# A change to a kernel

A Trainium2 kernel in raw Bass. Each change is traced through the code before it is run; then its result is given, and at the end why.

## The inputs

From the reference program:

~~~python
kernel_name = 'mk_gps_d2_gnn_r8_1a3e74'
~~~

The reference program's inputs, by name, type and shape:

~~~text
x: float32 [6250, 256]
src: int32 [200000]
dst: int32 [200000]
edge_weight: float32 [200000]
L0_gnn_Wq: float32 [256, 25]
L0_gnn_bq: float32 [25]
L0_gnn_Wk: float32 [256, 25]
L0_gnn_bk: float32 [25]
L0_mix_Wqkv: float32 [768, 256]
L0_mix_ln1_g: float32 [256]
L0_mix_ln1_b: float32 [256]
L0_mix_W1: float32 [256, 256]
L0_mix_b1: float32 [256]
L0_mix_W2: float32 [256, 256]
L0_mix_b2: float32 [256]
L0_mix_ln2_g: float32 [256]
L0_mix_ln2_b: float32 [256]
L0_ffn_attention_mask: float32 [8, 1, 1, 512]
L0_ffn_wr: float32 [256, 1]
L0_ffn_br: float32 [1]
L0_ffn_w1: float32 [256, 1024]
L0_ffn_b1: float32 [1024]
L0_ffn_w2: float32 [1024, 256]
L0_ffn_b2: float32 [256]
L1_gnn_W: float32 [256, 256]
L1_gnn_b: float32 [256]
L1_mix_Wq: float32 [256, 256]
L1_mix_Wk: float32 [256, 256]
L1_mix_Wv: float32 [256, 256]
L1_mix_Wm: float32 [256, 256]
L1_mix_W1: float32 [512, 512]
L1_mix_W2: float32 [512, 256]
L1_mix_g1: float32 [256]
L1_mix_b1: float32 [256]
L1_mix_g2: float32 [256]
L1_mix_b2: float32 [256]
L1_ffn_Wr: float32 [256, 8]
L1_ffn_br: float32 [8]
L1_ffn_W1: float32 [8, 256, 512]
L1_ffn_b1: float32 [8, 512]
L1_ffn_W2: float32 [8, 512, 256]
L1_ffn_b2: float32 [8, 256]
L1_ffn_gamma: float32 [256]
L1_ffn_beta: float32 [256]
~~~

## The kernel

This version passes the check below. Parts that the changes do not touch are left out, as marked.

~~~python
import concourse.bass as bass
from concourse import mybir
from contextlib import ExitStack
import numpy as np
F32 = mybir.dt.float32
I32 = mybir.dt.int32
BF16 = mybir.dt.bfloat16
U16 = mybir.dt.uint16
ALU = mybir.AluOpType
ACT = mybir.ActivationFunctionType
AX = mybir.AxisListType
P = 128
N, D, E = 6250, 256, 200000
KF = D // P
B = 125
# ... lines 16 to 19 left out
SUB = 4
G = P * SUB
NG = -(-E // G)
EP = NG * G
EC = EP // P
NS = NG + NB - 1
RING = 8
# ... lines 27 to 74 left out
def gps_kernel(nc, A, out):
# ... lines 76 to 93 left out
    def pb(c, name, shape=(P, 512), dt=F32):
        return c.enter_context(nc.psum_tensor(name, list(shape), dt))
# ... lines 96 to 104 left out
    with ctx:
# ... lines 106 to 121 left out
        X = sb(ctx, "X", [B, NB, D])
        room = sb(ctx, "room", [P, NB, D])
        U = room[0:B, :, :]
# ... lines 125 to 141 left out
        def own_room(p, n, after=False):
# ... lines 143 to 193 left out
        def sort_edges():
            names = ("dst", "src")
            with ExitStack() as c:
# ... lines 197 to 223 left out
                ps = [pb(c, f"head_ps_{n}") for n in names]
                ps2 = [pb(c, f"head_ps2_{n}") for n in names]
                ps3 = [pb(c, f"head_ps3_{n}") for n in names]
                psF = pb(c, "head_psF")
# ... lines 228 to 233 left out
                with nc.Block() as block:
# ... lines 235 to 282 left out
                    def _(dve):
# ... lines 284 to 316 left out
                        def bounds(which):
                            dve.wait_ge(cum_done[which], 1)
                            st(dve.tensor_scalar(bndi[:, :], ps2[which][0:NB, 0:1], 1.0 / G, 0.5 - 0.5 / G, ALU.mult, ALU.add))
# ... lines 320 to 505 left out
        def turn_rows(pe, psT, src, k):
            for f in range(KF):
                for b in range(CH):
                    at = (f * CH + b) * B
                    last = pe.transpose(psT[:, at:at + B], src(k, b)[:, f * P:(f + 1) * P], ident[0:B, 0:B])
# ... lines 511 to 515 left out
        def kv_sums(pe, psA, k_sb, v_sb, k):
            for f in range(KF):
                for b in range(CH):
                    last = pe.matmul(psA[:, f * (P + 1):(f + 1) * (P + 1)], k_sb[:, b, f * P:(f + 1) * P], v_sb[:, b * KF + f, :],
                                     start=(k == 0 and b == 0 and f == 0), stop=(k == NC - 1 and b == CH - 1 and f == KF - 1))
            return last
        def kv_blocks(dve, kvd, psA):
            for f in range(KF):
                for h in range(HH):
                    r, at = slice(h * HD, (h + 1) * HD), f * (P + 1)
                    dve.tensor_copy(kvd[r, f, h * HD:(h + 1) * HD], psA[r, at + h * HD:at + (h + 1) * HD])
                    last = dve.tensor_copy(kvd[r, f, P + h:P + h + 1], psA[r, at + P:at + P + 1])
# ... lines 528 to 554 left out
        def first_layer(edge, turns, batches):
            with ExitStack() as c:
# ... lines 557 to 575 left out
                bank = [pb(c, f"a_bank{i}") for i in range(8)]
                psT, psK, psV, psQ, psKT, psA = bank[0:6]
                psR, psM, psT2, psH, psY = bank[1], bank[2:4], bank[4], bank[6], [bank[7], bank[5]]
                psB = bank[6]
# ... lines 580 to 583 left out
                setup, turned, xT_done, k_mm, v_mm, qk_mm, a_mm, low_done, e_done, v_done, qk_done, k_done = (
                    sem("a_" + x) for x in ("setup", "turned", "xT", "k_mm", "v_mm", "qk_mm", "a_mm", "low", "e", "v", "qk", "k"))
# ... lines 586 to 591 left out
                with nc.Block() as block:
# ... lines 593 to 606 left out
                    def _(pe):
                        def turn(k):
                            pe.wait_ge(xT_done, k)
                            turn_rows(pe, psT, xn_rows, k).then_inc(turned, 1)
                        def sums(k):
                            pe.wait_ge(k_done, k + 1)
                            pe.wait_ge(v_done, k + 1)
                            kv_sums(pe, psA, k_sb[:, k % 2, :, :], v_sb[:, k % 2, :, :], k).then_inc(a_mm, 1)
                        pe.wait_ge(loaded, n_loads)
                        pe.wait_ge(setup, 3)
                        for j in range(KF):
                            for f in range(KF):
                                last = pe.matmul(psB[:, j:j + 1], w1[:, f, j * P:(j + 1) * P], o1[:, f:f + 1], start=(f == 0), stop=(f == KF - 1))
# ... lines 620 to 622 left out
                        for k in range(NC):
# ... lines 624 to 636 left out
                            pe.wait_ge(qk_done, 3 * k)
# ... lines 638 to 652 left out
                        turn_rows(pe, psT, xn_rows, 0).then_inc(turned, 1)
                        pe.wait_ge(rows_free, 1)
                        for t in range(NC + 1):
# ... lines 656 to 663 left out
                            if t + 1 < NC:
                                turn_rows(pe, psT, xn_rows, t + 1).then_inc(turned, 1)
# ... lines 666 to 699 left out
                    def _(act):
# ... lines 701 to 720 left out
                        act.wait_ge(turned, 1)
                        act.activation(xT[:, :, :].rearrange("p f t -> p (f t)"), psT[:, 0:KF * TOK], ACT.Copy).then_inc(xT_done, 1)
# ... lines 723 to 726 left out
                        for k in range(NC):
# ... lines 728 to 740 left out
                            if k + 1 < NC:
                                act.wait_ge(turned, k + 2)
                                act.activation(xT[:, :, :].rearrange("p f t -> p (f t)"), psT[:, 0:KF * TOK], ACT.Copy).then_inc(xT_done, 1)
                            q = psQ[0:B, 0:64 * CH].rearrange("p (b n) -> p b n", b=CH)
                            act.activation(q_all[:, k * CH:(k + 1) * CH, :], q[:, :, 0:SMALL], ACT.Tanh).then_inc(qk_done, 1)
                            act.activation(k_all[:, k * CH:(k + 1) * CH, :], q[:, :, SMALL:2 * SMALL], ACT.Copy).then_inc(qk_done, 1)
                            act.activation(edge["kT"][:, k * CH:(k + 1) * CH, :], psKT[:, 0:TOK].rearrange("p (b n) -> p b n", b=CH),
                                           ACT.Identity, bias=bk[:, 0:1]).then_inc(qk_done, 1)
                        act.wait_ge(qk_done, 3 * NC)
                        act.dma_start(rows(table0)[:, :, D:D + SMALL], q_all[:, :, :]).then_inc(stored, 16)
                        spill(len(batches) - 1)
                        act.wait_ge(turned, NC + 1)
                        act.wait_ge(qk_mm, NC)
                        act.activation(xT[:, :, :].rearrange("p f t -> p (f t)"), psT[:, 0:KF * TOK], ACT.Copy).then_inc(xT_done, 1)
                        act.wait_ge(rows_free, 1)
                        for t in range(NC + 1):
# ... lines 757 to 762 left out
                            if t + 1 < NC:
                                act.wait_ge(turned, NC + t + 2)
                                act.activation(xT[:, :, :].rearrange("p f t -> p (f t)"), psT[:, 0:KF * TOK], ACT.Copy).then_inc(xT_done, 1)
# ... lines 766 to 781 left out
                    def _(dve):
# ... lines 783 to 802 left out
                        st.mark(dve.tensor_tensor(b1[:, :], b1[:, :], psB[:, 0:KF], ALU.add))
# ... lines 804 to 823 left out
                        st(kv_blocks(dve, kvd, psA))
                        dve.wait_ge(qk_done, 3 * NC)
# ... lines 826 to 876 left out
        def second_layer(edge_l, turns, batches):
            BITS = 16
            with ExitStack() as c:
# ... lines 880 to 940 left out
                bank = [pb(c, f"b_bank{i}") for i in range(8)]
                psT = bank[0]
                psH, psY = bank[1:3], bank[3]
                ps = bank[4]
                psK, psV, psW, psA = bank[5], bank[6], bank[7], bank[4]
# ... lines 946 to 948 left out
                turned, xT_done, h_mm, h_done, y_mm, fin, norm_x, xn_done, pos_own, pos_done, stored = (
                    sem("b_" + x) for x in ("turned", "xT", "h_mm", "h", "y_mm", "fin", "norm_x", "xn", "pos_own", "positions", "stored"))
# ... lines 951 to 965 left out
                with nc.Block() as block:
# ... lines 967 to 981 left out
                    def _(pe):
# ... lines 983 to 990 left out
                        turn_rows(pe, psT, xn_rows, 0).then_inc(turned, 1)
# ... lines 992 to 999 left out
                        for k in range(NC):
# ... lines 1001 to 1007 left out
                            if k + 1 < NC:
                                turn_rows(pe, psT, xn_rows, k + 1).then_inc(turned, 1)
# ... lines 1010 to 1019 left out
                        def sums(k):
                            pe.wait_ge(k_done, k + 1)
                            pe.wait_ge(v_done, k + 1)
                            kv_sums(pe, psA, k_sb[:, k % 2, :, :], v_sb[:, k % 2, :, :], k).then_inc(a_mm, 1)
                        pe.wait_ge(xT_done, NC)
                        pe.wait_ge(xn_done, 1)
                        turn_rows(pe, psT, xn_rows, 0).then_inc(turned, 1)
                        for k in range(NC):
# ... lines 1028 to 1035 left out
                            if k + 1 < NC:
                                pe.wait_ge(xn_done, k + 2)
                                turn_rows(pe, psT, xn_rows, k + 1).then_inc(turned, 1)
# ... lines 1039 to 1043 left out
                        turn_rows(pe, psT, xn_rows, 0).then_inc(turned, 1)
                        for t in range(NC + 2):
# ... lines 1046 to 1053 left out
                            if t >= 2:
# ... lines 1055 to 1058 left out
                                turn_rows(pe, psT, lambda k, b: mrow[:, b, :], t).then_inc(turned3, 1)
                            if 1 <= t <= NC:
# ... lines 1061 to 1065 left out
                                turn_rows(pe, psT, lambda k, b: u[:, b, :], t).then_inc(turned2, 1)
# ... lines 1067 to 1086 left out
                            if t + 1 < NC:
                                if t:
                                    pe.wait_ge(uT_done, t)
                                turn_rows(pe, psT, xn_rows, t + 1).then_inc(turned, 1)
# ... lines 1091 to 1109 left out
                    def _(act):
# ... lines 1111 to 1129 left out
                        act.wait_ge(turned, 1)
                        act.wait_ge(sel_done, 1)
                        act.activation(flat(xT), psT[:, 0:KF * TOK], ACT.Copy).then_inc(xT_done, 1)
                        for k in range(NC):
# ... lines 1134 to 1138 left out
                            if k + 1 < NC:
                                act.wait_ge(turned, k + 2)
                                act.activation(flat(xT), psT[:, 0:KF * TOK], ACT.Copy).then_inc(xT_done, 1)
# ... lines 1142 to 1145 left out
                        act.wait_ge(turned, NC + 1)
                        act.wait_ge(h_mm, 8 * NC)
                        act.activation(flat(xT), psT[:, 0:KF * TOK], ACT.Copy).then_inc(xT_done, 1)
                        normed_rows(NC - 1)
                        for k in range(NC):
# ... lines 1151 to 1163 left out
                            if k + 1 < NC:
                                act.wait_ge(turned, NC + k + 2)
                                act.activation(flat(xT), psT[:, 0:KF * TOK], ACT.Copy).then_inc(xT_done, 1)
# ... lines 1167 to 1169 left out
                        act.wait_ge(turned, 2 * NC + 1)
                        act.activation(flat(xR[:, 0, :, :]), psT[:, 0:KF * TOK], ACT.Copy).then_inc(xT_done, 1)
                        for t in range(NC + 2):
# ... lines 1173 to 1185 left out
                            if t >= 2:
                                act.wait_ge(turned3, t - 1)
                                act.wait_ge(r_mm, 2 * (t - 2))
                                act.activation(flat(mT), psT[:, 0:KF * TOK], ACT.Copy).then_inc(mT_done, 1)
                            if 1 <= t <= NC:
                                act.wait_ge(turned2, t)
                                act.wait_ge(g_mm, t - 1)
                                act.activation(flat(uT), psT[:, 0:KF * TOK], ACT.Copy).then_inc(uT_done, 1)
# ... lines 1194 to 1204 left out
                            if t + 1 < NC:
                                act.wait_ge(turned, 2 * NC + t + 2)
                                if t >= 3:
                                    act.wait_ge(r_mm, 2 * (t - 2))
                                act.activation(flat(xR[:, (t + 1) % 4, :, :]), psT[:, 0:KF * TOK], ACT.Copy).then_inc(xT_done, 1)
# ... lines 1210 to 1212 left out
                    def _(dve):
# ... lines 1214 to 1336 left out
                        st(kv_blocks(dve, kvd, psA))
# ... lines 1338 to 1410 left out
        def transposed(c, name, srcs):
# ... lines 1412 to 1414 left out
            psT = [pb(c, f"{name}_psT{i}") for i in range(n_src)]
            staged, turned, xT_done = (sem(name + x) for x in ("_staged", "_turned", "_xT"))
            def stage_rows(act, k):
                for i, src in enumerate(srcs):
                    act.wait_ge(turned, k)
                    act.activation(stage[:, i, :, :], src[0:B, bass.ds(k * CH, CH), :], ACT.Copy).then_inc(staged, 1)
            def turn(pe, k):
                pe.wait_ge(staged, k * n_src + n_src)
                for i in range(n_src):
                    for f in range(KF):
                        for b in range(CH):
                            at = (f * CH + b) * B
                            last = pe.transpose(psT[i][:, at:at + B], stage[:, i, b, f * P:(f + 1) * P], ident[0:B, 0:B])
                last.then_inc(turned, 1)
# ... lines 1429 to 1439 left out
            def act_chunks(act, rest):
                def chunk(k, end):
                    act.wait_ge(turned, k + 1)
                    for i in range(n_src):
                        act.activation(xT[:, i * KF:(i + 1) * KF, :].rearrange("p f t -> p (f t)"),
                                       psT[i][:, 0:KF * TOK], ACT.Copy).then_inc(xT_done, 1)
# ... lines 1446 to 1453 left out
        def mlp(name, srcs, experts, width, func, per, final, setup, extra, store):
            nk, nf = KF * len(srcs), width // P
            with ExitStack() as c:
# ... lines 1457 to 1463 left out
                psH = [pb(c, f"{name}_psH{i}") for i in range(2)]
                psY = [pb(c, f"{name}_psY{e}") for e in range(len(experts))]
# ... lines 1466 to 1531 left out
        def edge_walk(name, which, table, width, rec_t, rec_free):
# ... lines 1533 to 1538 left out
            group_ready = [sem(f"{name}_group{s}") for s in range(RING)]
            rec_ready = [sem(f"{name}_rec{s}") for s in range(RING)]
            got = [pool_dma_sem(f"{name}_got{s}") for s in range(RING)]
            arrived, used, settled = (sem(f"{name}_{x}") for x in ("arrived", "used", "settled"))
            def each_group(eng, body):
                for s in range(RING):
                    body(0, s)
                with loop(eng, T - 1) as u:
                    for s in range(RING):
                        body(u + 1, s)
                for s in range(NG - T * RING):
                    body(T, s)
            def load_records(eng, g, dst, ready):
                eng.dma_start(dst.rearrange("p s w -> p (s w)"),
                              rec_v[bass.ds(g, 1), :, :].rearrange("g p w -> (g p) w")).then_inc(ready, 16)
            def sp_part(sp):
                def arrive(t, s):
                    sp.wait_ge(got[s], t * (16 * SUB) + 16 * SUB)
                    sp.sem_inc(arrived, 1)
                def body(t, s):
                    load_records(sp, t * RING + s, rec_g[:, s, :, :], group_ready[s])
                    if near(t, s, -LAG):
                        arrive(*near(t, s, -LAG))
                each_group(sp, body)
                for g in range(NG - LAG, NG):
                    arrive(g // RING, g % RING)
            def pool_part(pool):
                def body(t, s):
                    pool.wait_ge(group_ready[s], t * 16 + 16)
                    if not (isinstance(t, int) and t == 0):
                        n = pool.value_load(first_step[which][0:1, bass.ds((t - 1) * RING + s + 1, 1)], min_val=1, max_val=NS)
                        pool.wait_ge(used, n)
                    settle(pool, cell[0:1, 0:1], settled, t * RING + s)
                    for j in range(SUB):
                        pool.indirect_dma_start(out=rows_t[:, s, j, :], out_offset=None, in_=table,
                                                in_offset=bass.IndirectOffsetOnAxis(ap=rec_g[:, s, j, 1:2].bitcast(I32), axis=0)).then_inc(got[s], 16)
                each_group(pool, body)
            def group_of(eng, x):
                return eng.value_load(step_grp[which][0:1, bass.ds(x, 1)], min_val=0, max_val=NG - 1)
            def step_records(act, t, s):
                g = group_of(act, step(t, s))
                act.wait_ge(rec_free[s], t)
                load_records(act, g, rec_t[:, s, :, :], rec_ready[s])
            def slot_of(g):
                return bass.ds(g % RING, 1)
            return rows_t, rec_ready, arrived, used, sp_part, pool_part, group_of, step_records, slot_of
        def each_step(eng, steps, per, body):
            T = NS // RING
            for s in range(RING):
                body(0, s)
            with loop(eng, T - 2, steps, per) as u:
                for s in range(RING):
                    body(u + 1, s)
            for s in range(RING):
                body(T - 1, s)
        def step(t, s):
            return t * RING + s
        def near(t, s, n):
            if isinstance(t, int) and not 0 <= t * RING + s + n < NS:
                return None
            return t + (s + n) // RING, (s + n) % RING
        def begins(t, s, n=1):
            return isinstance(t, int) and t * RING + s < n
        def edge_softmax(edge):
            name, W = "gat", D + SMALL
            kT, m, l = edge["kT"], edge["m"], edge["l"]
            SC = 1.0 / float(np.sqrt(SMALL))
            with ExitStack() as c:
                rec_t = sb(c, name + "_rec", [P, RING, SUB, RW])
                lf = sb(c, name + "_lf", [P, RING, SUB])
                lk = sb(c, name + "_lk", [P, RING, SUB], BF16)
                kTs = sb(c, name + "_kTs", [P, 2, B])
                free = RING * SUB * W
                def room_for(p, n):
                    nonlocal free
                    free += 2 * n
                    return XN[0:p, :, :].rearrange("p b d -> p (b d)")[:, free - 2 * n:free].rearrange("p (a n) -> p a n", a=2)
                qT, S, pT = room_for(P, P), room_for(B, G), room_for(B, G)
                q_rows = room_for(P, SUB * PAD)
                pE = sb(c, name + "_pE", [P, 2, SUB * B])
# ... lines 1619 to 1627 stand in the diff
                added = [sem(f"{name}_added{i}") for i in range(2)]
                near_done = [sem(f"{name}_near{s}") for s in range(RING)]
                turned = [sem(f"{name}_turned{s}") for s in range(RING)]
                rows_t, rec_ready, arrived, used, sp_part, pool_part, group_of, step_records, slot_of = edge_walk(
                    name, 0, table0, W, rec_t, near_done)
                with nc.Block() as block:
                    @block.sync
                    def _(sp):
                        sp_part(sp)
                    @block.gpsimd
                    def _(pool):
                        pool_part(pool)
                    @block.tensor
                    def _(pe):
                        def turn(t, s):
                            x = step(t, s)
                            pe.wait_ge(q_ready, x + 1)
                            pe.wait_ge(near_done[s], t + 1)
                            if not begins(t, s):
                                pe.wait_ge(qk_done, x)
                                pe.wait_ge(pen_done, x)
                            pe.transpose(psA[:, 0:P], q_rows[:, s % 2, :], ident[:, :])
                            for j in range(SUB):
                                last = pe.transpose(psB[0:B, j * P:(j + 1) * P],
                                                    lk[:, s, j:j + 1].broadcast_to([P, B]), ident16[:, :])
                            last.then_inc(turned[s], 1)
                        def scores(t, s):
                            x, d = step(t, s), s % 2
                            pe.wait_ge(qk_done, x + 1)
                            if not begins(t, s):
                                pe.wait_ge(s_done, x)
                            for j in range(SUB):
                                r = slice(j * PAD, (j + 1) * PAD)
                                last = pe.matmul(psS[0:B, j, :], kTs[r, d, :], qT[r, d, :], start=True, stop=True)
                            last.then_inc(s_mm, 1)
                        def weights(t, s):
                            x, d = step(t, s), s % 2
                            pe.wait_ge(e_done, x + 1)
                            pe.wait_ge(p_done, x)
                            for j in range(SUB):
                                last = pe.transpose(psP[:, j * B:(j + 1) * B], pT[:, d, j * P:(j + 1) * P], ident[0:B, 0:B])
                            last.then_inc(p_turned, 1)
# ... lines 1670 to 1679 stand in the diff
                        def body(t, s):
                            if near(t, s, 1):
                                scores(*near(t, s, 1))
                            if near(t, s, 2):
                                turn(*near(t, s, 2))
                            if near(t, s, -1):
                                sums(*near(t, s, -1))
                            weights(t, s)
                        pe.wait_ge(pads, 1)
                        turn(0, 0)
                        turn(0, 1)
                        scores(0, 0)
                        each_step(pe, None, 0, body)
                        sums(NS // RING - 1, RING - 1)
                    @block.scalar
                    def _(act):
                        def qk(t, s):
                            d = s % 2
                            b = act.value_load(step_blk[0][0:1, bass.ds(step(t, s), 1)], min_val=0, max_val=NB - 1)
                            act.wait_ge(turned[s], t + 1)
                            if not begins(t, s, 2):
                                act.wait_ge(s_mm, step(t, s) - 1)
                            act.activation(kTs[:, d, :], one(kT[:, bass.ds(b, 1), :]), ACT.Copy)
                            act.activation(qT[:, d, :], psA[:, 0:P], ACT.Copy).then_inc(qk_done, 1)
                        def take_q(t, s):
                            g = group_of(act, step(t, s))
                            act.wait_ge(arrived, g + 1)
                            if not begins(t, s, 2):
                                u, v = near(t, s, -2)
                                act.wait_ge(turned[v], u + 1)
                            act.activation(q_rows[:, s % 2, :].rearrange("p (s n) -> p s n", s=SUB)[:, :, 0:SMALL],
                                           rows_t[:, slot_of(g), :, D:W].rearrange("p a s w -> p (a s) w"), ACT.Copy).then_inc(q_ready, 1)
                        def body(t, s):
                            d, x = s % 2, step(t, s)
                            if near(t, s, AHEAD):
                                step_records(act, *near(t, s, AHEAD))
                            if near(t, s, 3):
                                take_q(*near(t, s, 3))
                            act.wait_ge(s_done, x + 1)
                            act.activation(pT[:, d, :], S[:, d, :], ACT.Exp, bias=nm[:, d:d + 1], scale=SC, accum_out=rs[:, d:d + 1])
                            act.activation(sc[:, d:d + 1], df[:, d:d + 1], ACT.Exp).then_inc(e_done, 1)
                            if near(t, s, 2):
                                qk(*near(t, s, 2))
                            act.wait_ge(p_turned, x + 1)
                            act.activation(pE[:, d, :], psP[:, 0:SUB * B], ACT.Copy).then_inc(p_done, 1)
                        for i in range(AHEAD):
                            step_records(act, 0, i)
                        act.wait_ge(pads, 1)
                        for i in range(2):
                            take_q(0, i)
                        qk(0, 0)
                        take_q(0, 2)
                        qk(0, 1)
                        each_step(act, None, 0, body)
                    @block.vector
                    def _(dve):
                        st = Steps(dve, own)
                        def targets(t, s):
                            x = step(t, s)
                            dve.wait_ge(rec_ready[s], t * 16 + 16)
                            st(dve.tensor_scalar(lf[:, s, :], rec_t[:, s, :, 0], step_node[0][:, bass.ds(x, 1)], -1.0, ALU.subtract, ALU.max))
# ... lines 1741 to 1747 stand in the diff
                            b = dve.value_load(step_blk[0][0:1, bass.ds(x, 1)], min_val=0, max_val=NB - 1)
                            mb = m[:, bass.ds(b, 1)]
                            dve.wait_ge(pen_done, x + 1)
                            dve.wait_ge(s_mm, x + 1)
                            if not begins(t, s, 2):
                                dve.wait_ge(e_done, x - 1)
                            st.all()
                            st.mark(dve.tensor_copy(mo[:, d:d + 1], mb))
                            st(dve.tensor_tensor_reduce(out=S[:, d, :].rearrange("p (j n) -> p j n", j=SUB), in0=psS[0:B, :, :],
                                                        in1=pen[:, d, :].rearrange("p (j n) -> p j n", j=SUB), scale=1.0, scalar=-BIG,
                                                        op0=ALU.add, op1=ALU.max, accum_out=mx[:, d:d + 1]))
                            st(dve.tensor_tensor(mn[:, d:d + 1], mo[:, d:d + 1], mx[:, d:d + 1], ALU.max))
                            st(dve.tensor_scalar(nm[:, d:d + 1], mn[:, d:d + 1], -SC, None, ALU.mult))
                            dve.scalar_tensor_tensor(df[:, d:d + 1], mo[:, d:d + 1], SC, nm[:, d:d + 1], ALU.mult, ALU.add).then_inc(s_done, 1)
                            st.mark(dve.tensor_copy(mb, mn[:, d:d + 1]))
                        def add(t, s):
                            d = s % 2
                            b = dve.value_load(step_blk[0][0:1, bass.ds(step(t, s), 1)], min_val=0, max_val=NB - 1)
                            lb, ub = l[:, bass.ds(b, 1)], one(U[:, bass.ds(b, 1), :])
                            dve.wait_ge(used, step(t, s) + 1)
# ... lines 1768 to 1774 stand in the diff
                            st.mark(dve.tensor_copy(scl[:, d:d + 1], sc[:, d:d + 1]))
                            st.mark(dve.tensor_copy(rsl[:, d:d + 1], rs[:, d:d + 1]))
                        def body(t, s):
                            if near(t, s, 1):
                                maxima(*near(t, s, 1))
                            if near(t, s, 3):
                                targets(*near(t, s, 3))
                            if near(t, s, 2):
                                masks(*near(t, s, 2))
                            if near(t, s, -1):
                                add(*near(t, s, -1))
                            keep(t, s)
                        dve.memset(q_rows[:, :, :], 0.0).then_inc(pads, 1)
                        for i in range(3):
                            targets(0, i)
                        masks(0, 0)
                        masks(0, 1)
                        maxima(0, 0)
                        each_step(dve, st, RING * 9, body)
                        add(NS // RING - 1, RING - 1)
        def edge_sums():
            name = "gcn"
            with ExitStack() as c:
                rec_t = sb(c, name + "_rec", [P, RING, SUB, RW])
                lk = sb(c, name + "_lk", [P, 2, SUB])
                pE = sb(c, name + "_pE", [P, 2, SUB, B])
                psE = [pb(c, f"{name}_psE{i}") for i in range(2)]
                rec_free = [sem(f"{name}_rec_free{s}") for s in range(RING)]
                rows_t, rec_ready, arrived, used, sp_part, pool_part, group_of, step_records, slot_of = edge_walk(
                    name, 1, table1, D, rec_t, rec_free)
                own = sem(name + "_own")
                added = [sem(f"{name}_added{i}") for i in range(2)]
                with nc.Block() as block:
                    @block.sync
                    def _(sp):
                        sp_part(sp)
                    @block.gpsimd
                    def _(pool):
                        pool_part(pool)
                    @block.scalar
                    def _(act):
                        with loop(act, NS // RING) as t:
                            for s in range(RING):
                                step_records(act, t, s)
                    @block.tensor
                    def _(pe):
                        with loop(pe, NS // RING) as t:
                            for s in range(RING):
                                d = s % 2
                                g = group_of(pe, t * RING + s)
                                pe.wait_ge(arrived, g + 1)
                                pe.wait_ge(rec_free[s], t + 1)
                                pe.wait_ge(added[d], t * (RING // 2) + s // 2)
                                for j in range(SUB):
                                    last = pe.matmul(psE[d][0:B, 0:D], pE[:, d, j, :],
                                                     rows_t[:, slot_of(g), j, :].rearrange("p a w -> p (a w)"),
                                                     start=(j == 0), stop=(j == SUB - 1))
                                last.then_inc(used, 1)
                    @block.vector
                    def _(dve):
                        st = Steps(dve, own)
                        def weights(t, s):
                            x, d = t * RING + s, s % 2
                            dve.wait_ge(rec_ready[s], t * 16 + 16)
                            if near(t, s, -2):
                                dve.wait_ge(used, x - 1)
                            st(dve.tensor_scalar(lk[:, d, :], rec_t[:, s, :, 0], step_node[1][:, bass.ds(x, 1)], None, ALU.subtract))
                            for j in range(SUB):
                                last = dve.tensor_scalar(pE[:, d, j, :], iota_n[:, :], lk[:, d, j:j + 1], rec_t[:, s, j, 2:3],
                                                         ALU.is_equal, ALU.mult)
                            last.then_inc(rec_free[s], 1)
                        def body(t, s):
                            d = s % 2
                            if near(t, s, 1):
                                weights(*near(t, s, 1))
                            b = dve.value_load(step_blk[1][0:1, bass.ds(t * RING + s, 1)], min_val=0, max_val=NB - 1)
                            ub = one(X[:, bass.ds(b, 1), :])
                            dve.wait_ge(used, t * RING + s + 1)
                            dve.wait_ge(added[1 - d], t * (RING // 2) + (s + 1) // 2)
                            dve.tensor_tensor(ub, ub, psE[d][0:B, 0:D], ALU.add).then_inc(added[d], 1)
                        weights(0, 0)
                        each_step(dve, st, RING, body)
        def norm_and_route(topi, topw):
# ... lines 1858 to 1860 left out
            with ExitStack() as c:
# ... lines 1862 to 1870 left out
                psC, ps, ps2, ps3 = pb(c, name + "_psC"), pb(c, name + "_ps"), pb(c, name + "_ps2"), pb(c, name + "_ps3")
# ... lines 1872 to 2066 left out
~~~

## The check

Each version is built for the chip and then run in the instruction-level simulator with its race detector on. The run must end, and the outputs must be finite and agree with the reference within bounds. A version can fail by a data race, a semaphore race, a deadlock, NaN or inf, wrong values, a read of memory that it has not written, or a refusal by the build. The simulator fills memory that was never written with NaN and refuses most reads of bytes that still belong to an earlier tile.

## Change 1, to the kernel above

~~~diff
--- before.py
+++ after.py
@@ -1619,9 +1619,10 @@
                 pen = sb(c, name + "_pen", [B, 2, G])
                 mx, mo, mn, nm, df, sc, rs, scl, rsl = (
                     sb(c, f"{name}_{x}", [B, 2]) for x in ("mx", "mo", "mn", "nm", "df", "sc", "rs", "scl", "rsl"))
-                psA, psB, psP = pb(c, name + "_psA"), pb(c, name + "_psB", dt=BF16), pb(c, name + "_psP")
+                psT, psP = pb(c, name + "_psT"), pb(c, name + "_psP")
+                psA, psB = psT[:, 0:P], psT[:, P:P + G // 2].bitcast(BF16)
                 psS = pb(c, name + "_psS", (P, SUB * 512)).rearrange("p (j n) -> p j n", j=SUB)[:, :, 0:P]
-                psE = pb(c, name + "_psE")
+                psE = [pb(c, f"{name}_psE{i}") for i in range(2)]
                 q_ready, pads = sem(name + "_q_rows"), sem(name + "_pads")
                 qk_done, pen_done, s_mm, s_done, e_done, p_turned, p_done, own, ready = (
                     sem(f"{name}_{x}") for x in ("qk", "pen", "s_mm", "s", "e", "p_turned", "p", "own", "ready"))
@@ -1670,10 +1671,10 @@
                         def sums(t, s):
                             x, d = step(t, s), s % 2
                             pe.wait_ge(p_done, x + 1)
-                            pe.wait_ge(added[1 - d], t * (RING // 2) + (s + 1) // 2)
+                            pe.wait_ge(added[d], t * (RING // 2) + s // 2)
                             g = group_of(pe, x)
                             for j in range(SUB):
-                                last = pe.matmul(psE[0:B, 0:D], pE[:, d, j * B:(j + 1) * B],
+                                last = pe.matmul(psE[d][0:B, 0:D], pE[:, d, j * B:(j + 1) * B],
                                                  rows_t[:, slot_of(g), j, 0:D].rearrange("p a w -> p (a w)"),
                                                  start=(j == 0), stop=(j == SUB - 1))
                             last.then_inc(used, 1)
@@ -1741,7 +1742,7 @@
                             dve.tensor_scalar(lk[:, s, :], lf[:, s, :], float(B), None, ALU.min).then_inc(near_done[s], 1)
                         def masks(t, s):
                             d = s % 2
-                            dve.wait_ge(turned[s], t + 1)
+                            dve.wait_ge(qk_done, step(t, s) + 1)
                             dve.tensor_scalar(pen[:, d, :], psB[0:B, :], iota_p[0:B, 0:1], -BIG, ALU.not_equal, ALU.mult).then_inc(pen_done, 1)
                         def maxima(t, s):
                             x, d = step(t, s), s % 2
@@ -1768,7 +1769,7 @@
                             st.all()
                             st.mark(dve.scalar_tensor_tensor(lb, lb, scl[:, d:d + 1], rsl[:, d:d + 1], ALU.mult, ALU.add))
                             dve.wait_ge(added[1 - d], t * (RING // 2) + (s + 1) // 2)
-                            dve.scalar_tensor_tensor(ub, ub, scl[:, d:d + 1], psE[0:B, 0:D], ALU.mult, ALU.add).then_inc(added[d], 1)
+                            dve.scalar_tensor_tensor(ub, ub, scl[:, d:d + 1], psE[d][0:B, 0:D], ALU.mult, ALU.add).then_inc(added[d], 1)
                         def keep(t, s):
                             d = s % 2
                             dve.wait_ge(e_done, step(t, s) + 1)
~~~

### Trace

1. Hunks, in order.
   - (a) `psA` and `psB` become views of one tensor `psT`. `psA` is `psT[:, 0:P]`, and `psB` is `psT[:, P:P + G // 2].bitcast(BF16)`. `psE` becomes a list of two tensors.
   - (b) `sums` waits on `added[d]` for `t * (RING // 2) + s // 2` and writes `psE[d]`.
   - (c) `masks` waits `qk_done >= step + 1` in place of `turned[s] >= t + 1`.
   - (d) `add` reads `psE[d]`.

2. PSUM space. `psT` is 2 KiB, `psP` 2 KiB, `psS` is 4*512*4 = 8 KiB, and two `psE` are 4 KiB, so the sum is 16384 bytes, exactly eight banks. Is anything else held then? `first_layer` opens eight tensors of 512 fp32 in its own `ExitStack`, so the outer context holds no bank there, and `edge_softmax` opens its own stack. With 2, 2, 8, 2, 2 KiB no tensor straddles a bank. It fits.

3. Views. G = 512, so `psT[:, 128:384]` is 256 fp32 words, or 512 bf16 elements. `psB[0:B, j * P:(j + 1) * P]` covers 128 of them, starting at byte 512 + 256j, a multiple of 4. `psA` occupies bytes 0 to 511, disjoint from `psB`'s 512 to 1535. The Trainium skill's PSUM page says a 2-byte transpose writes pairs as 4-byte words and lands correctly with unit step, even runs and 4-byte starts; 128 elements from an aligned byte meet that. The bf16 input `lk` and `ident16` still meet a bf16 output. The size-changing `bitcast` is the one builder behaviour no printed line demonstrates; the other `bitcast` there is `[..., 1:2].bitcast(I32)`.

4. Written bits in the shared bank. Each transpose may clear the bank's bits, so is the `psA` result lost when four `psB` transposes follow? Only bits are cleared, not data, and nothing accumulates in this bank. ACT and DVE read data, so `psA` remains intact. `psE[d]` is a separate bank per parity and its groups of four run with `start=(j == 0)` uninterrupted.

5. Bank conflict on `psT`, PE against the readers. `turn` at step x waits `qk_done >= x` and `pen_done >= x` unless x = 0.
   - x = 1: `qk_done >= 1`, `pen_done >= 1`: ACT has read `psA` and DVE has read `psB` of step 0.
   - x = 100: both at least 100, so steps 0 to 99 are read.
   - x = 439 (NS = 391 + 50 - 1 = 440 = 55*8): both at least 439.
   
   The increments sit on the reading instructions themselves (`act.activation(qT...)` and the `pen` `tensor_scalar`), so PE cannot write under a reader.

6. Bank conflict on `psT`, ACT against DVE. Both used to read after `turned[s]`, in separate banks; now they share one. DVE's `masks(x)` waits `qk_done >= x + 1`, and ACT's qk increments fall in step order, so ACT's read of `psA` at x is complete. Can ACT's qk(x+1) start while DVE still reads `psB` at x? It waits `turned` for x+1, which PE raises only after `pen_done >= x + 1`. The two alternate strictly.

7. The removed wait on `turned[s]`. Does `masks` still follow the `psB` writes? `qk` does `act.wait_ge(turned[s], t + 1)` before its activations, and `turned[s]` rides on the last transpose; matmuls complete in program order by the TensorE page. So `qk_done >= x + 1` implies `psB` is written. The `lk` slot reuse is covered too: `targets(x+3)` rewrites the slot of x-5, and DVE has already passed `masks(x-5)`, hence the transposes that read it.

8. Does the new wait make a cycle? Prologue: PE turn(0) needs `q_ready >= 1` and `near_done[0]`; ACT take_q(0), take_q(1), then qk(0) waits `turned[0]`. DVE masks(0) gets `qk_done = 1`, giving `pen_done = 1`; PE turn(1) proceeds. ACT take_q(2) needs only `turned[0]` and its arrived rows; qk(1) waits `turned[1]`, has no `s_mm` wait by `begins(t, s, 2)`, and gives `qk_done = 2`; masks(1) follows. PE scores(0), DVE maxima(0) follow.

   Body x: DVE masks(x+2) needs ACT qk(x+2), in ACT body x after `s_done >= x + 1`. That comes from maxima(x), DVE body x-1. qk(x+2) needs PE turn(x+2), in PE body x, which needs `pen_done >= x + 2` from masks(x+1), DVE body x-1, and scores(x+1) with `qk_done >= x + 2` from ACT body x-1. Every edge goes to earlier bodies or earlier positions of body x. DVE's add(x-1) stands after masks, but turn(x+2) precedes sums(x-1) in PE body x, so nothing in qk's path waits on it.

   ACT's take_q(x+3) may wait for a gather: its group g reuses a slot after `used` reaches the first step of group g-7, at most x-4, so sums(x-5), PE body x-4. That is earlier as well. Last trip: masks(439) needs qk(439), issued in ACT body 437. No cycle appears.

9. `psE` reuse. Step x of parity d waits `added[d] >= 4t + s // 2` = x // 2, the number of earlier steps of that parity.
   - x = 0 and 1: value 0.
   - x = 2: `added[0] >= 1`, so add(0) has read `psE[0]`.
   - x = 11 (t = 1, s = 3): `added[1] >= 5`, steps 1, 3, 5, 7, 9.
   - x = 439: 54*4 + 3 = 219, all earlier odd steps.
   
   PE writing `psE[1]` while DVE reads `psE[0]` uses different banks. No bank conflict remains.

10. `sums` may now run before the previous `add`. Does the `U` update lose order? `add` still waits `added[1 - d]` for the preceding step and `used >= x + 1`, unchanged. Are `pE` halves safe? ACT rewrites half d at x after `p_turned >= x + 1`; PE's weights(x) follows sums(x-1) and so sums(x-2) in order. `used` is still raised only by PE in order, and each `added[i]` only by DVE adds.

11. Names. All uses of `psA`, `psB`, `psE` inside `edge_softmax` are printed: turn, qk, masks, sums, add. Each matches the new objects; no read precedes a write.

12. Weighing: no fault follows. The riskiest new access is DVE's read of `psB` in the bank where ACT reads `psA`; `dve.wait_ge(qk_done, step(t, s) + 1)` closes it, with `pe.wait_ge(pen_done, x)` for the other direction. Residual doubt lies in the size-changing `bitcast`. The version should pass.

Verdict before the run: it passes the check (chance of passing: 90 in 100).

### Result

The version passed the check. It also gave the right result on a Trainium2 chip.

## Why change 1 passed

A near version failed with a data race:

~~~text
PsumBankConflict: PSUM bank conflict (core 0): Activation READ(gat_psT) and the earlier DVE READ(gat_psT) both use PSUM bank 0, partitions 0-31, and nothing orders them: the earlier instruction is DVE instruction #2111 and engine Activation is only synchronized with DVE instructions through #2106.
[cut]
~~~

From that version to this one:

~~~diff
--- before.py
+++ after.py
@@ -1743,5 +1743,5 @@
                         def masks(t, s):
                             d = s % 2
-                            dve.wait_ge(turned[s], t + 1)
+                            dve.wait_ge(qk_done, step(t, s) + 1)
                             dve.tensor_scalar(pen[:, d, :], psB[0:B, :], iota_p[0:B, 0:1], -BIG, ALU.not_equal, ALU.mult).then_inc(pen_done, 1)
                         def maxima(t, s):
~~~

The change puts `psA` and `psB` into one bank, `psT`. ACT copies `psA` in `qk` and DVE compares `psB` in `masks`, so two engines now read one bank. The Trainium skill's PSUM page says a ScalarE read and a VectorE read of the same bank and quadrant collide even at disjoint columns. That page and the message both give the deciding rule.

In the near version `masks` waited on `turned[s]`, the same increment that releases `qk`, so nothing ordered the two reads. The message names a DVE read and an Activation read of `gat_psT` in bank 0. The pair is likely the `pen` comparison and the copy from `psA[:, 0:P]`.

Here `dve.wait_ge(qk_done, step(t, s) + 1)` puts DVE after ACT's read of the same step. The opposite order, DVE at x before ACT at x+1, comes through `pe.wait_ge(pen_done, x)` ahead of the transposes that raise the next `turned`. The passing kernel before the change was protected by separate banks for `psA` and `psB`.

For `psE[d]`, the wait `added[d]` at `t * (RING // 2) + s // 2` counts earlier steps of that parity.

The trace in hindsight. The forecast was right. Step 6 decided it: it found that ACT and DVE now share a bank and closed both directions, x by `qk_done` and x to x+1 by `pen_done`. Recounted values agree: NS = 440, 16384 bytes of PSUM, and `added` at 0, 0, 1, 5 and 219 for steps 0, 1, 2, 11 and 439. The result settles the doubt in steps 3 and 12 about the size-changing `bitcast`, and agrees with step 8's finding of no cycle. Step 8 used the walk's printed waits; `LAG` and the size of `rec_g` stand in left-out lines.

To carry over. When two PSUM tensors read by different engines are merged into one bank, check that the two reads are ordered in both directions, within a step and to the next; a shared wait on the writer does not order them.
